# Weight folding in the first phase moved from the vector engine to the scalar engine, with the PE's fold and first gate matmuls placed later in the first trip

A Trainium2 kernel in raw Bass, reviewed for correctness before it was run.

## The reference

~~~python
import numpy as np
import jax
import jax.numpy as jnp
def _softmax(x, axis=-1):
    return jax.nn.softmax(x, axis=axis)
def _gelu(x):
    return jax.nn.gelu(x, approximate=True)
def _silu(x):
    return jax.nn.silu(x)
def _sigmoid(x):
    return jax.nn.sigmoid(x)
def _layernorm(x, axis=-1, eps=1e-05):
    m = jnp.mean(x, axis=axis, keepdims=True)
    v = jnp.var(x, axis=axis, keepdims=True)
    return (x - m) / jnp.sqrt(v + eps)
def _scatter_add(tgt, idx, src, axis=0):
    return tgt.at[idx].add(src)
def _segment_sum(src, seg, n):
    return jax.ops.segment_sum(src, seg, n)
kernel_name = 'mk_seq_postln_d1_jaxref_r8_57fcf7'
def setup_inputs(seed: int=0):
    np.random.seed(seed)
    _w = jnp.asarray
    def _L0_attn_setup():
        import jax, jax.numpy as jnp
        import numpy as np
        B, S, E = (2, 256, 128)
        INNER = 256
        NH = 4
        K = 4
        PH, PD = (64, 4)
        def _forward(x, W_up, conv_w, conv_b, Wq, Wk, Wv, W_ig, b_ig, W_fg, b_fg, norm_w, skip, W_down):
            Bx, Sx, _ = x.shape
            x_inner = x @ W_up
            x_mlstm, z = jnp.split(x_inner, 2, axis=-1)
            Kk = conv_w.shape[0]
            x_pad = jnp.pad(x_mlstm, ((0, 0), (Kk - 1, 0), (0, 0)))
            x_conv = sum((x_pad[:, i:i + Sx, :] * conv_w[i] for i in range(Kk))) + conv_b
            x_act = jax.nn.swish(x_conv)
            def headwise(t, W):
                H, o, d = W.shape
                return jnp.einsum('bshd,hod->bsho', t.reshape(Bx, Sx, H, d), W).reshape(Bx, Sx, H * o)
            q = headwise(x_act, Wq)
            k = headwise(x_act, Wk)
            v = headwise(x_mlstm, Wv)
            Dm = q.shape[-1]
            NHn = b_ig.shape[0]
            DH = Dm // NHn
            qh = q.reshape(Bx, Sx, NHn, DH).transpose(0, 2, 1, 3)
            kh = k.reshape(Bx, Sx, NHn, DH).transpose(0, 2, 1, 3)
            vh = v.reshape(Bx, Sx, NHn, DH).transpose(0, 2, 1, 3)
            if_in = jnp.concatenate([q, k, v], axis=-1)
            ig = (if_in @ W_ig + b_ig).transpose(0, 2, 1)[..., None]
            fg = (if_in @ W_fg + b_fg).transpose(0, 2, 1)[..., None]
            log_f = jax.nn.log_sigmoid(fg)
            lfc = jnp.concatenate([jnp.zeros((Bx, NHn, 1, 1), log_f.dtype), jnp.cumsum(log_f, axis=2)], axis=2)
            lfm = lfc - jnp.swapaxes(lfc, -2, -1)
            mask = jnp.tril(jnp.ones((Sx + 1, Sx + 1), bool))
            lfm = jnp.where(mask, lfm, -jnp.inf)[:, :, 1:, 1:]
            logD = lfm + jnp.swapaxes(ig, -2, -1)
            mD = jnp.max(logD, axis=-1, keepdims=True)
            Dmat = jnp.exp(logD - mD)
            C = jnp.einsum('bnsd,bntd->bnst', qh, kh) * DH ** (-0.5) * Dmat
            norm = jnp.maximum(jnp.abs(C.sum(-1, keepdims=True)), jnp.exp(-mD))
            h = jnp.einsum('bnst,bntd->bnsd', C / (norm + 1e-06), vh)
            mu = h.mean(-1, keepdims=True)
            var = ((h - mu) ** 2).mean(-1, keepdims=True)
            hn = ((h - mu) * jax.lax.rsqrt(var + 1e-06)).transpose(0, 2, 1, 3).reshape(Bx, Sx, Dm)
            hn = hn * norm_w
            h_state = (hn + skip * x_act) * jax.nn.swish(z)
            return h_state @ W_down
        key = jax.random.key(seed)
        ks = jax.random.split(key, 10)
        f = lambda k, shape, s=0.02: jax.random.normal(k, shape, jnp.float32) * s
        return dict(x=jax.random.normal(ks[0], (B, S, E), jnp.float32), W_up=f(ks[1], (E, 2 * INNER)), conv_w=f(ks[2], (K, INNER), 0.1), conv_b=jnp.zeros((INNER,), jnp.float32), Wq=f(ks[3], (PH, PD, PD), 0.3), Wk=f(ks[4], (PH, PD, PD), 0.3), Wv=f(ks[5], (PH, PD, PD), 0.3), W_ig=f(ks[6], (3 * INNER, NH), 0.01), b_ig=jnp.zeros((NH,), jnp.float32), W_fg=f(ks[7], (3 * INNER, NH), 0.01), b_fg=jnp.linspace(3.0, 6.0, NH).astype(jnp.float32), norm_w=jnp.ones((INNER,), jnp.float32), skip=jnp.ones((INNER,), jnp.float32), W_down=f(ks[8], (INNER, E)))
    _L0_attn_in = _L0_attn_setup()
    def _L0_ffn_setup():
        import jax, jax.numpy as jnp
        import numpy as np
        B, S, D, H, E, K = (2, 128, 128, 64, 16, 4)
        HS = 2 * H
        def silu(z):
            return z * jax.nn.sigmoid(z)
        key = jax.random.key(seed)
        ks = jax.random.split(key, 8)
        sc = lambda fan_in: 1.0 / np.sqrt(fan_in)
        x = jax.random.normal(ks[0], (B, S, D), jnp.float32)
        gate_w = jax.random.normal(ks[1], (E, D), jnp.float32) * sc(D)
        ws_in = jax.random.normal(ks[2], (D, HS), jnp.float32) * sc(D)
        vs_in = jax.random.normal(ks[3], (D, HS), jnp.float32) * sc(D)
        ws_out = jax.random.normal(ks[4], (HS, D), jnp.float32) * sc(HS)
        e_win = jax.random.normal(ks[5], (E, D, H), jnp.float32) * sc(D)
        e_vin = jax.random.normal(ks[6], (E, D, H), jnp.float32) * sc(D)
        e_wout = jax.random.normal(ks[7], (E, H, D), jnp.float32) * sc(H)
        return {'x': x, 'gate_w': gate_w, 'ws_in': ws_in, 'vs_in': vs_in, 'ws_out': ws_out, 'e_win': e_win, 'e_vin': e_vin, 'e_wout': e_wout}
    _L0_ffn_in = _L0_ffn_setup()
    _d = {'L0_attn_x': _L0_attn_in['x'], 'L0_attn_W_up': _L0_attn_in['W_up'], 'L0_attn_conv_w': _L0_attn_in['conv_w'], 'L0_attn_conv_b': _L0_attn_in['conv_b'], 'L0_attn_Wq': _L0_attn_in['Wq'], 'L0_attn_Wk': _L0_attn_in['Wk'], 'L0_attn_Wv': _L0_attn_in['Wv'], 'L0_attn_W_ig': _L0_attn_in['W_ig'], 'L0_attn_b_ig': _L0_attn_in['b_ig'], 'L0_attn_W_fg': _L0_attn_in['W_fg'], 'L0_attn_b_fg': _L0_attn_in['b_fg'], 'L0_attn_norm_w': _L0_attn_in['norm_w'], 'L0_attn_skip': _L0_attn_in['skip'], 'L0_attn_W_down': _L0_attn_in['W_down'], 'L0_ffn_gate_w': _L0_ffn_in['gate_w'], 'L0_ffn_ws_in': _L0_ffn_in['ws_in'], 'L0_ffn_vs_in': _L0_ffn_in['vs_in'], 'L0_ffn_ws_out': _L0_ffn_in['ws_out'], 'L0_ffn_e_win': _L0_ffn_in['e_win'], 'L0_ffn_e_vin': _L0_ffn_in['e_vin'], 'L0_ffn_e_wout': _L0_ffn_in['e_wout']}
    _x0 = _d['L0_attn_x']
    _d['L0_attn_x'] = jax.random.normal(jax.random.fold_in(jax.random.key(seed), 1), (8, 1024, 128), dtype=_x0.dtype)
    del _x0
    return _d
def reference(L0_attn_x, L0_attn_W_up, L0_attn_conv_w, L0_attn_conv_b, L0_attn_Wq, L0_attn_Wk, L0_attn_Wv, L0_attn_W_ig, L0_attn_b_ig, L0_attn_W_fg, L0_attn_b_fg, L0_attn_norm_w, L0_attn_skip, L0_attn_W_down, L0_ffn_gate_w, L0_ffn_ws_in, L0_ffn_vs_in, L0_ffn_ws_out, L0_ffn_e_win, L0_ffn_e_vin, L0_ffn_e_wout):
    def _L0_attn_ref(x, W_up, conv_w, conv_b, Wq, Wk, Wv, W_ig, b_ig, W_fg, b_fg, norm_w, skip, W_down):
        import jax, jax.numpy as jnp
        import numpy as np
        B, S, E = (2, 256, 128)
        INNER = 256
        NH = 4
        K = 4
        PH, PD = (64, 4)
        def _forward(x, W_up, conv_w, conv_b, Wq, Wk, Wv, W_ig, b_ig, W_fg, b_fg, norm_w, skip, W_down):
            Bx, Sx, _ = x.shape
            x_inner = x @ W_up
            x_mlstm, z = jnp.split(x_inner, 2, axis=-1)
            Kk = conv_w.shape[0]
            x_pad = jnp.pad(x_mlstm, ((0, 0), (Kk - 1, 0), (0, 0)))
            x_conv = sum((x_pad[:, i:i + Sx, :] * conv_w[i] for i in range(Kk))) + conv_b
            x_act = jax.nn.swish(x_conv)
            def headwise(t, W):
                H, o, d = W.shape
                return jnp.einsum('bshd,hod->bsho', t.reshape(Bx, Sx, H, d), W).reshape(Bx, Sx, H * o)
            q = headwise(x_act, Wq)
            k = headwise(x_act, Wk)
            v = headwise(x_mlstm, Wv)
            Dm = q.shape[-1]
            NHn = b_ig.shape[0]
            DH = Dm // NHn
            qh = q.reshape(Bx, Sx, NHn, DH).transpose(0, 2, 1, 3)
            kh = k.reshape(Bx, Sx, NHn, DH).transpose(0, 2, 1, 3)
            vh = v.reshape(Bx, Sx, NHn, DH).transpose(0, 2, 1, 3)
            if_in = jnp.concatenate([q, k, v], axis=-1)
            ig = (if_in @ W_ig + b_ig).transpose(0, 2, 1)[..., None]
            fg = (if_in @ W_fg + b_fg).transpose(0, 2, 1)[..., None]
            log_f = jax.nn.log_sigmoid(fg)
            lfc = jnp.concatenate([jnp.zeros((Bx, NHn, 1, 1), log_f.dtype), jnp.cumsum(log_f, axis=2)], axis=2)
            lfm = lfc - jnp.swapaxes(lfc, -2, -1)
            mask = jnp.tril(jnp.ones((Sx + 1, Sx + 1), bool))
            lfm = jnp.where(mask, lfm, -jnp.inf)[:, :, 1:, 1:]
            logD = lfm + jnp.swapaxes(ig, -2, -1)
            mD = jnp.max(logD, axis=-1, keepdims=True)
            Dmat = jnp.exp(logD - mD)
            C = jnp.einsum('bnsd,bntd->bnst', qh, kh) * DH ** (-0.5) * Dmat
            norm = jnp.maximum(jnp.abs(C.sum(-1, keepdims=True)), jnp.exp(-mD))
            h = jnp.einsum('bnst,bntd->bnsd', C / (norm + 1e-06), vh)
            mu = h.mean(-1, keepdims=True)
            var = ((h - mu) ** 2).mean(-1, keepdims=True)
            hn = ((h - mu) * jax.lax.rsqrt(var + 1e-06)).transpose(0, 2, 1, 3).reshape(Bx, Sx, Dm)
            hn = hn * norm_w
            h_state = (hn + skip * x_act) * jax.nn.swish(z)
            return h_state @ W_down
        return _forward(x, W_up, conv_w, conv_b, Wq, Wk, Wv, W_ig, b_ig, W_fg, b_fg, norm_w, skip, W_down)
    def _L0_ffn_ref(x, gate_w, ws_in, vs_in, ws_out, e_win, e_vin, e_wout):
        import jax, jax.numpy as jnp
        import numpy as np
        B, S, D, H, E, K = (2, 128, 128, 64, 16, 4)
        HS = 2 * H
        def silu(z):
            return z * jax.nn.sigmoid(z)
        b, s, d = x.shape
        T = b * s
        xf = x.reshape(T, d)
        g = jax.nn.sigmoid(xf @ gate_w.T)
        topv, topi = jax.lax.top_k(g, K)
        wn = topv / jnp.sum(topv, axis=-1, keepdims=True)
        combine = jnp.zeros_like(g).at[jnp.arange(T)[:, None], topi].add(wn)
        hin = jnp.einsum('td,edh->eth', xf, e_win)
        vin = jnp.einsum('td,edh->eth', xf, e_vin)
        h = silu(hin) * vin * combine.T[:, :, None]
        routed = jnp.einsum('eth,ehd->td', h, e_wout)
        shared = silu(xf @ ws_in) * (xf @ vs_in) @ ws_out
        return (shared + routed).reshape(b, s, d)
    x = L0_attn_x
    x = _layernorm(x + _L0_attn_ref(x, L0_attn_W_up, L0_attn_conv_w, L0_attn_conv_b, L0_attn_Wq, L0_attn_Wk, L0_attn_Wv, L0_attn_W_ig, L0_attn_b_ig, L0_attn_W_fg, L0_attn_b_fg, L0_attn_norm_w, L0_attn_skip, L0_attn_W_down), axis=-1)
    x = _layernorm(x + _L0_ffn_ref(x, L0_ffn_gate_w, L0_ffn_ws_in, L0_ffn_vs_in, L0_ffn_ws_out, L0_ffn_e_win, L0_ffn_e_vin, L0_ffn_e_wout), axis=-1)
    return x
_drawn_inputs = setup_inputs
def setup_inputs(seed=0):
    import zlib
    import numpy as np
    out = dict(_drawn_inputs(seed))
    spreads = {'L0_attn_conv_b': (0.0, 0.1),
     'L0_attn_b_ig': (0.0, 0.698),
     'L0_attn_norm_w': (1.0, 0.6),
     'L0_attn_skip': (1.0, 0.6)}
    factors = {'L0_attn_W_ig': 30.767, 'L0_attn_W_fg': 64.0}
    for name, (base, spread) in spreads.items():
        noise = np.random.default_rng([zlib.crc32(name.encode()), seed]).standard_normal(out[name].shape)
        drawn = base * np.exp(spread * noise) if base else spread * noise
        out[name] = jnp.asarray(drawn.astype(out[name].dtype))
    for name, factor in factors.items():
        out[name] = (out[name] * factor).astype(out[name].dtype)
    return out
~~~

## The kernel before

This version passed the check below.

Parts that the change does not touch are left out, as marked.

~~~python
from contextlib import ExitStack
import concourse.bass as bass
from concourse import mybir
F32 = mybir.dt.float32
F32R = mybir.dt.float32r
BF16 = mybir.dt.bfloat16
ALU = mybir.AluOpType
ACT = mybir.ActivationFunctionType
AX = mybir.AxisListType
P = 128
EPS_MIX = 1e-6
EPS_LN = 1e-5
NEG = -1e30
def mixer_moe_block(nc, x, W_up, conv_w, conv_b, Wq, Wk, Wv, W_ig, b_ig, W_fg, b_fg, norm_w, skip,
                    W_down, gate_w, ws_in, vs_in, ws_out, e_win, e_vin, e_wout, out):
    B, S, E = x.shape
    INNER = W_up.shape[1] // 2
    NH = b_ig.shape[0]
    DH = INNER // NH
    DV = DH + 1
    TAPS = conv_w.shape[0]
    HALO = TAPS - 1
    NP = INNER // P
    NX, _, HX = e_win.shape
    NJ = NX * HX // P
    TOPK = 4
    G = 512
    NC = G // P
    HALVES = S // G
    NG = B * HALVES
    CS = S // P
    R = B * NH
    QD = Wq.shape[1]
# ... lines 34 to 36 left out
    xact_d = nc.dram_tensor("xact_scratch", [NG, P, NP * G], F32).ap()
    xt_d = nc.dram_tensor("xt_scratch", [NG, P, G], F32).ap()
    max_d = nc.dram_tensor("max_scratch", [NG, NH, G], F32).ap()
    inter_d = nc.dram_tensor("inter_scratch", [NG, NH, G], F32).ap()
    decay_d = nc.dram_tensor("decay_scratch", [NH, B, CS], F32).ap()
    with ExitStack() as ctx:
        def sb(name, shape, dt=F32):
            return ctx.enter_context(nc.sbuf_tensor(name, shape, dt))
        def sem(name):
            return ctx.enter_context(nc.semaphore(name))
# ... lines 47 to 50 left out
        bank = [ctx.enter_context(nc.psum_tensor(f"bank{i}", [P, 512], F32)) for i in range(8)]
# ... lines 52 to 59 left out
        VB, VN, VS = TAPS, TAPS + 1, TAPS + 2
# ... lines 61 to 95 left out
        VEC_DMAS = 5
        MIXER_DMAS = 9
        FFN_DMAS = 6
        p1 = ExitStack()
        def sb1(name, shape, dt=F32):
            return p1.enter_context(nc.sbuf_tensor(name, shape, dt))
# ... lines 102 to 158 left out
        D = sb("D", [P, 2, 2, 2, NP, P])
        C = sb("C", [P, 2, 2, NP, P])
# ... lines 161 to 182 left out
        Y = sb("Y", [P, NC, E])
# ... lines 184 to 364 left out
        def _(pool):
            pool.memset(ident[:], 0.0).then_inc(pool_const, 1)
            pool.memset(ident_bf[:], 0.0).then_inc(pool_const, 1)
            pool.memset(block_mask[:], 1.0).then_inc(pool_const, 1)
            pool.memset(center[:], -1.0 / DH).then_inc(pool_const, 1)
            pool.memset(pair_rows[:], 0.0).then_inc(pool_const, 1)
            pool.memset(xm[:, 0, :, 0:HALO], 0.0).then_inc(pool_const, 1)
# ... lines 372 to 378 left out
            pool.affine_select(out=center[:, 0:DH], in_=center[:, 0:DH], compare_op=ALU.is_ge, fill=0.0,
                               base=DH - 1, pattern=[[0, DH]], channel_multiplier=-1).then_inc(pool_const, 1)
            pool.affine_select(out=center[:, DH:P], in_=center[:, DH:P], compare_op=ALU.is_ge, fill=0.0,
                               base=-DH, pattern=[[0, DH]], channel_multiplier=1).then_inc(pool_const, 1)
            pool.wait_ge(pool_const, 11)
            pool.affine_select(out=bm, in_=bm, compare_op=ALU.is_ge, fill=0.0, base=QD - 1,
# ... lines 385 to 413 left out
            for f in range(HALVES):
                pool.wait_ge(xact_stored[f], 16 * B)
                pool.wait_ge(xt_stored[f], 16 * B)
                pool.wait_ge(gate_out[f], B)
            pool.memset(vals[:, :, :, DH:DV], 1.0).then_inc(phase2_const, 1)
            masked = pool.to_reg(NEG)
            def args(g, kp):
# ... lines 421 to 439 left out
            def weigh_queries(g):
                pool.wait_ge(xa_in, 16 * (g + 1))
                pool.wait_ge(inter_in, 32 * (g + 1))
                prev(pool, u_mm[NC - 1], g)
                pool.tensor_tensor(qs[:], xa[:], inter_w[:], ALU.mult).then_inc(qs_done, 1)
            def mix(g, f):
                dec = decay[:].rearrange("p s (g k) -> p g k s", k=NC)[:, bass.ds(g, 1)].rearrange("p g k s -> p (g k) s")
                for k in range(NC):
# ... lines 448 to 451 left out
                    pool.tensor_tensor(kept[:], state[:], dec[:, k, :].unsqueeze(2).to_broadcast([P, NP, 2 * DV]),
                                       ALU.mult).then_inc(kept_done[k], 1)
                    if k == 0:
                        prev(pool, down_mm, g)
                        alone(pool)
                    if k < NP:
                        pool.tensor_scalar(mixed[:, k], xa[:, k], vecs[:, k, VS:VS + 1], None, ALU.mult
                                           ).then_inc(skip_done, 1)
                    if k in (1, 2) and not (isinstance(g, int) and g == NG - 1):
                        args(g + 1, k - 1)
                for kp in range(2):
# ... lines 463 to 466 left out
                    pool.wait_ge(rh_done, nth(g, 2, kp))
                    pool.tensor_tensor(hn[:, c].rearrange("p k (h d) -> p (k h) d", d=DH),
                                       u_sb[:, c].rearrange("p k h d -> p (k h) d")[:, :, 0:DH],
                                       r_h[:, c].rearrange("p k h -> p (k h)").unsqueeze(2).to_broadcast([P, 2 * NH, DH]),
                                       ALU.mult).then_inc(hn_done, 1)
                pool.wait_ge(ve1_done, g + 1)
                power(rs1[:], ve1[:], rs1_done)
                if f is not None:
                    ffn(f)
                if not (isinstance(g, int) and g == NG - 1):
                    weigh_queries(g + 1)
            def ffn(f):
# ... lines 479 to 485 left out
            pool.memset(state[:], 0.0).then_inc(phase2_const, 1)
            pool.memset(gext[:, :, NX:NX + TOPK], -1.0).then_inc(phase2_const, 1)
            pool.memset(half[:], -0.5).then_inc(phase2_const, 1)
            pool.memset(comb3[:], 0.0).then_inc(phase2_const, 1)
# ... lines 490 to 495 left out
        def _(act):
            def copy(dst, src):
                return act.activation(dst, src, ACT.Copy)
            def phase1_xact(b, f):
                if not (isinstance(b, int) and b == 0):
                    act.wait_ge(xact_stored[f], 16 * b)
                    act.wait_ge(gate_mm[f], b)
                for p in range(NP):
                    act.wait_ge(tap_done[f], b * NP * TAPS + HALO * NP + p + 1)
                    i = act.activation(xact[:, f, p], acc[:, f, p], ACT.Silu)
                i.then_inc(xact_done[f], 1)
            def phase1_xt(b, f):
                act.wait_ge(xt_mm[f], b + 1)
                if not (isinstance(b, int) and b == 0):
                    act.wait_ge(gate_x_mm[f], b)
                    act.wait_ge(xt_stored[f], 16 * b)
                copy(x_hi[:, f], bank[0][:])
                copy(x_t[:, f], bank[0][:]).then_inc(xt_out[f], 1)
            def phase1(b):
                first, last = isinstance(b, int) and b == 0, isinstance(b, int) and b == B - 1
                for f in range(HALVES):
                    if not first:
                        act.wait_ge(tap_done[f], b * NP * TAPS)
                    for p in range(NP):
                        act.wait_ge(up_mm[f], b * 2 * NP + p + 1)
                        copy(xm[:, f, p, HALO:], bank[1 + p][:]).then_inc(up_out[f], 1)
                    if f == 0:
                        phase1_xt(b, 1)
                    elif not last:
                        phase1_xt(b + 1, 0)
                    if f == 1:
                        phase1_xact(b, 0)
                    elif not first:
                        phase1_xact(b - 1, 1)
                    if f == 0:
                        act.wait_ge(up_out[0], b * 2 * NP + NP)
                        copy(xm[:, 1, :, 0:HALO], xm[:, 0, :, G:G + HALO]).then_inc(halo_done, 1)
                    for p in range(NP):
                        act.wait_ge(up_mm[f], b * 2 * NP + NP + p + 1)
                        act.activation(silu_z[:, p, bass.ds(b * S + f * G, G)], bank[3 + p][:], ACT.Silu
                                       ).then_inc(up_out[f], 1)
                    if not first:
                        phase1_gates(b - 1, f)
            def phase1_gates(b, f):
                act.wait_ge(gate_mm[f], b + 1)
                dst = gates[:, f * NC:(f + 1) * NC].rearrange("p k t r -> p (k t) r")[:, :, bass.ds(b * NH, NH)]
                copy(dst, bank[5 + f][:, 0:NC * 2 * NH].rearrange("p (k h) -> p k h", h=NH)).then_inc(gate_out[f], 1)
            def mix_front(g):
                for p in range(NP):
                    act.wait_ge(key_mm[p], g + 1)
                    prev(act, keytok_mm[1], g)
                    copy(keyT[:, p], bank[1 + p][:]).then_inc(key_out[p], 1)
                act.wait_ge(val_mm[0], g + 1)
                copy(vals[:, 0:2, :, 0:DH].rearrange("p k h d -> p (k h) d"),
                     bank[3][:].rearrange("p (q d) -> p q d", d=DH)).then_inc(val_out[0], 1)
            def decays(g):
                for q in range(4):
                    act.wait_ge(arg_masked, nth(g, 4, q))
                    d = D[:, q // 2, q % 2].rearrange("p k s t -> p (k s t)")
                    act.activation(d, d, ACT.Exp).then_inc(D_done, 1)
            def mix(g, f):
                if f is not None:
                    ffn_head(f)
                for j in range(NJ + 1):
                    if f is not None:
                        ffn_slot(f, j)
                    if j in U_SLOT:
                        k = U_SLOT[j]
                        act.wait_ge(u_mm[k], g + 1)
                        if k == 0:
                            prev(act, hn_done, g, 2)
                        copy(u_sb[:, k].rearrange("p h d -> p (h d)"), bank[3][:, 0:NH * DV]).then_inc(u_out[k], 1)
                        if k % 2:
                            c = slice(k - 1, k + 1)
                            act.wait_ge(u_out[k], g + 1)
                            if k == 1:
                                prev(act, ssq_done, g, 2)
                            else:
                                act.wait_ge(ssq_done, nth(g, 2, 0))
                            act.activation(sq[:].rearrange("p k h d -> p (k h) d"),
                                           u_sb[:, c].rearrange("p k h d -> p (k h) d")[:, :, 0:DH],
                                           ACT.Square).then_inc(sq_done, 1)
                last = isinstance(g, int) and g == NG - 1
                if not last:
                    decays(g + 1)
                if not last:
                    mix_front(g + 1)
            def ffn_head(f):
                act.wait_ge(yT_mm, f + 1)
                prev2(act, z2_done, f)
                copy(yT[:], bank[7][:]).then_inc(yT_out, 1)
                copy(yT_hi[:], bank[7][:]).then_inc(yT_hi_done, 1)
                act.wait_ge(logit_mm, f + 1)
                act.activation(ge[:].rearrange("p k e -> p (k e)"), bank[6][:, 0:NC * NX], ACT.Exp,
                               scale=-1.0).then_inc(ge_done, 1)
            def ffn_slot(f, j):
                if j == 2:
                    act.wait_ge(combT_mm, f + 1)
                    copy(combT[:], bank[6][0:3 * NX, 0:G // 2].bitcast(BF16)).then_inc(combT_out, 1)
                act.wait_ge(hin_mm, nth(f, NJ + 1, j))
                if j >= 2:
# ... lines 597 to 601 left out
                    ffn_slot(f, j)
            phase1_xt(0, 0)
            phase1(0)
            with act.Fori(1, B - 1) as b:
                phase1(b)
            phase1(B - 1)
            phase1_gates(B - 1, 0)
            phase1_xact(B - 1, 1)
            phase1_gates(B - 1, 1)
            act.wait_ge(row_mm, 1)
            for c in range(2):
                act.activation(abs_f[:, c * 512:(c + 1) * 512], bank[2 + c][0:R, :], ACT.Abs, bias=b_f[:]).then_inc(act_scan, 1)
            act.wait_ge(act_scan, 2)
            act.activation(exp_f[:], abs_f[:], ACT.Exp, scale=-1.0).then_inc(act_scan, 1)
            act.wait_ge(act_scan, 3)
            act.activation(log_f[:], exp_f[:], ACT.Ln, bias=1.0).then_inc(act_scan, 1)
            mix_front(0)
            for n, rows in ((9, rows_inter), (10, rows_decay), (11, rows_w)):
                act.wait_ge(dve_scan, n)
                act.activation(rows[:], rows[:], ACT.Exp).then_inc(act_scan, 1)
            act.wait_ge(dve_scan, 12)
            act.activation(rows_floor[:], rows_floor[:], ACT.Exp, scale=-1.0).then_inc(act_scan, 1)
            decays(0)
            groups(act, mix, ffn)
        @block.vector
        def _(dve):
            dve.wait_ge(up_w_in, 16)
            dve.tensor_copy(up_hi[:], w_up[:]).then_inc(up_split, 1)
            dve.wait_ge(up_split, 1)
            dve.tensor_tensor(up_lo[:], w_up[:], up_hi[:].bitcast(F32), ALU.subtract).then_inc(up_split, 1)
            dve.wait_ge(vec_mm, 1)
            dve.tensor_copy(vecs[:].rearrange("p s d -> p (s d)"), bank[7][:, 0:NP * 8]).then_inc(vec_out, 1)
            dve.wait_ge(vec_out, 1)
            def fold():
                dve.wait_ge(fold1_mm, 1)
                dve.tensor_scalar(w_key[:].rearrange("p s d -> p (s d)"), bank[5][:, 0:INNER], DH ** -0.5, None, ALU.mult)
                dve.tensor_copy(v_center[:].rearrange("p s d -> p (s d)"), bank[5][:, INNER:])
                dve.tensor_copy(w_up_t[:].rearrange("p s d -> p (s d)"), bank[6][:, 0:INNER])
                n8, small = 2 * NH * NP, bank[6][:, INNER:]
                dve.tensor_copy(g_act[:].rearrange("p s d -> p (s d)"), small[:, 0:n8])
                dve.tensor_copy(g_v[:].rearrange("p s d -> p (s d)"), small[:, n8:2 * n8])
                dve.tensor_copy(w_gate[:], small[:, 2 * n8:2 * n8 + NX]).then_inc(fold1_out, 1)
                dve.wait_ge(fold2_mm, 1)
                dve.tensor_copy(w_val[:], bank[7][:, 0:INNER])
                dve.tensor_copy(g_x[:], bank[7][:, INNER:INNER + 2 * NH]).then_inc(weights_ready, 1)
            def phase1(b):
                first = isinstance(b, int) and b == 0
                for f in range(HALVES):
                    for t in range(TAPS):
                        for p in range(NP):
                            a, src = acc[:, f, p], xm[:, f, p, t:t + G]
                            if t == 0:
                                dve.wait_ge(up_out[f], b * 2 * NP + p + 1)
                                if f == 1:
                                    dve.wait_ge(halo_done, b + 1)
                                if not first:
                                    dve.wait_ge(xact_done[f], b)
                                i = dve.tensor_scalar(a, src, vecs[:, p, 0:1], vecs[:, p, VB:VB + 1], ALU.mult, ALU.add)
                            else:
                                dve.wait_ge(tap_done[f], b * NP * TAPS + (t - 1) * NP + p + 1)
                                i = dve.scalar_tensor_tensor(a, src, vecs[:, p, t:t + 1], a, ALU.mult, ALU.add)
                            i.then_inc(tap_done[f], 1)
                    if first and f == 0:
                        fold()
            phase1(0)
            with dve.Fori(1, B) as b:
                phase1(b)
            for c in range(2):
                dve.wait_ge(act_scan, c + 1)
                dve.tensor_scalar(min_f[:, c * 512:(c + 1) * 512], bank[2 + c][0:R, :], b_f[:], 0.0, ALU.add, ALU.min
                                  ).then_inc(dve_scan, 1)
            dve.wait_ge(row_mm, 2)
            for c in range(2):
                dve.tensor_scalar(pre_i[:, c * 512:(c + 1) * 512], bank[c][0:R, :], b_i[:], None, ALU.add
                                  ).then_inc(dve_scan, 1)
            dve.wait_ge(dve_scan, 4)
            dve.wait_ge(act_scan, 4)
            dve.tensor_tensor_scan(lfc[:], min_f[:], log_f[:], 0.0, ALU.add, ALU.subtract).then_inc(dve_scan, 1)
            dve.wait_ge(dve_scan, 5)
            dve.tensor_tensor(rows_a[:], pre_i[:], lfc[:], ALU.subtract).then_inc(dve_scan, 1)
            dve.wait_ge(dve_scan, 6)
            dve.tensor_tensor_scan(run_max[:], rows_a[:], rows_a[:], -3e38, ALU.max, ALU.max).then_inc(dve_scan, 1)
            dve.memset(before[:, 0:1], NEG)
            dve.wait_ge(dve_scan, SCAN_MAX)
            ends = run_max[:].rearrange("r (c t) -> r c t", t=P)[:, :, P - 1]
            dve.tensor_copy(before[:, 1:CS], ends[:, 0:CS - 1]).then_inc(dve_scan, 1)
            chunks = lambda t: t[:].rearrange("r (c t) -> r c t", t=P)
            wide = lambda t: t.unsqueeze(2).to_broadcast([R, CS, P])
            dve.wait_ge(dve_scan, 8)
            dve.tensor_tensor(chunks(rows_inter), wide(before[:]), chunks(run_max), ALU.subtract).then_inc(dve_scan, 1)
            dve.tensor_tensor(rows_decay[:], before[:], ends, ALU.subtract).then_inc(dve_scan, 1)
            def back(i, dst):
                dve.wait_ge(back_mm, i + 1)
                d = dst[:].rearrange("p b f k h -> p b (f k) h")
                s = bank[4 + i][:, 0:CS * R].rearrange("p (c b h) -> p b c h", b=B, h=NH)
                if dst is floor_tok:
                    dve.tensor_scalar(d, s, EPS_MIX, None, ALU.add).then_inc(back_out, 1)
                else:
                    dve.tensor_copy(d, s).then_inc(back_out, 1)
# ... lines 701 to 709 left out
            def val_evac(g):
                dve.wait_ge(val_mm[1], g + 1)
                dve.tensor_copy(vals[:, 2:4, :, 0:DH].rearrange("p k h d -> p (k h) d"),
                                bank[0][:].rearrange("p (q d) -> p q d", d=DH)).then_inc(val_out[1], 1)
            def weigh_scores(g, kp):
                for par in range(2):
# ... lines 716 to 719 left out
                    dve.tensor_tensor(C[:, par].rearrange("p k s t -> p (k s t)"), bank[1 + par][:],
                                      D[:, kp, par].rearrange("p k s t -> p (k s t)"), ALU.mult
                                      ).then_inc(C_done[kp][par], 1)
            def weigh_keys(g, kp):
                dve.wait_ge(keytok_mm[kp], g + 1)
                dve.tensor_tensor(keys[:].rearrange("p k (h d) -> p (k h) d", d=DH),
                                  bank[0][:].rearrange("p (q d) -> p q d", d=DH),
                                  of_group(w_tok, g)[:, 2 * kp:2 * kp + 2, :].rearrange("p k h -> p (k h)")
                                  .unsqueeze(2).to_broadcast([P, 2 * NH, DH]), ALU.mult).then_inc(keytok_out[kp], 1)
            def update_state(g, k):
                dve.wait_ge(upd_mm[k], g + 1)
                dve.wait_ge(kept_done[k], g + 1)
                new = bank[0][:, 0:NP * 2 * DV].rearrange("p (s d) -> p s d", s=NP)
                for par in range(2):
                    r, c = slice(par * DH, (par + 1) * DH), slice(par * DV, (par + 1) * DV)
                    i = dve.tensor_tensor(state[r, :, c], kept[r, :, c], new[r, :, c], ALU.add)
                i.then_inc(state_done[k], 1)
            def head_scale(g, kp):
                c, now = slice(2 * kp, 2 * kp + 2), nth(g, 2, kp)
                dve.wait_ge(u_out[2 * kp + 1], g + 1)
                total = u_sb[:, c, :, DH]
                dve.scalar_tensor_tensor(nrm[:, c], total, -1.0, total, ALU.mult, ALU.max).then_inc(nrm_done[0], 1)
                dve.wait_ge(nrm_done[0], now)
                dve.scalar_tensor_tensor(nrm1[:, c], nrm[:, c], EPS_MIX, of_group(floor_tok, g)[:, c], ALU.add, ALU.max
                                         ).then_inc(nrm_done[1], 1)
                dve.wait_ge(nrm_done[1], now)
                dve.scalar_tensor_tensor(nrm2[:, c], nrm1[:, c], EPS_MIX, nrm1[:, c], ALU.mult, ALU.mult
                                         ).then_inc(nrm_done[2], 1)
                dve.wait_ge(sq_done, now)
# ... lines 749 to 751 left out
                dve.wait_ge(ssq_done, now)
                dve.scalar_tensor_tensor(var_h[:, c], ssq[:, c], 1.0 / DH, nrm2[:, c], ALU.mult, ALU.add
                                         ).then_inc(nrm_done[3], 1)
            def gate_heads(g):
                dve.wait_ge(skip_done, nth(g, NP, NP - 1))
                for p in range(NP):
                    dve.wait_ge(hnT_mm[p], g + 1)
                    dve.scalar_tensor_tensor(mixed[:, p], bank[1 + p][:], vecs[:, p, VN:VN + 1], mixed[:, p],
                                             ALU.mult, ALU.add).then_inc(mixed_done[p], 1)
                for p in range(NP):
                    dve.wait_ge(mixed_done[p], g + 1)
                    dve.tensor_tensor(mixed[:, p], mixed[:, p], silu_z[:, p, bass.ds(g * G, G)], ALU.mult
                                      ).then_inc(hs_done[p], 1)
            flat = lambda t: t[:].rearrange("p k e -> p (k e)")
            def statistics(g, src, st, mv, ve, st_s, mv_s, ve_s):
# ... lines 767 to 774 left out
                dve.wait_ge(mv_s, g + 1)
                dve.tensor_scalar(ve[:], mv[:, :, 1], EPS_LN, None, ALU.add).then_inc(ve_s, 1)
            def normalise(dst, src, mv, rs, s):
                for k in range(NC):
                    i = dve.tensor_scalar(dst[:, k], src[:, k], mv[:, k, 0:1], rs[:, k:k + 1], ALU.subtract, ALU.mult)
                i.then_inc(s, 1)
            def mixer_out(g):
# ... lines 782 to 818 left out
            def routing(f, part):
                def after(n):
                    dve.wait_ge(route, f * ROUTE + n)
                if part == 0:
                    dve.wait_ge(ge_done, f + 1)
                    dve.tensor_scalar(ge1[:], ge[:], 1.0, None, ALU.add).then_inc(route, 1)
                    after(1)
                    dve.reciprocal(gext[:, :, 0:NX], ge1[:]).then_inc(route, 1)
                elif part == 1:
                    after(2)
# ... lines 829 to 839 left out
                elif part == 2:
                    after(5)
                    dve.tensor_tensor(chosen[:], gext[:, :, 0:NX], rest[:, :, 0:NX], ALU.subtract).then_inc(route, 1)
                    after(6)
                    dve.tensor_reduce(csum[:], chosen[:], AX.X, ALU.add).then_inc(route, 1)
# ... lines 845 to 860 left out
            def ffn_slot(f, j):
                if j <= NJ:
# ... lines 863 to 866 left out
                    dst = h2 if j == 0 else h1
                    dve.tensor_tensor(dst[:, j % 2], s_in[:, j % 2], bank[5][:], ALU.mult).then_inc(h1_done, 1)
                if j >= 2:
                    dve.wait_ge(h1_done, nth(f, NJ + 1, j - 1))
                    dve.wait_ge(bc_mm, nth(f, NJ, j - 2))
                    dve.tensor_tensor(h2[:, (j - 1) % 2], h1[:, (j - 1) % 2], bank[6][:], ALU.mult).then_inc(h2_done, 1)
            def ffn_sum(f):
                dve.wait_ge(o_mm, f + 1)
# ... lines 875 to 881 left out
            def ffn(f):
                routing(f, 0)
                for j in range(NJ + 2):
                    ffn_slot(f, j)
                    if j == 0:
                        routing(f, 1)
                        routing(f, 2)
                    elif j == 1:
                        routing(f, 3)
                ffn_sum(f)
# ... lines 892 to 896 left out
        def _(pe):
            pe.wait_ge(pool_const, IDENT)
            def fold():
                pe.wait_ge(blocks_made, 1)
                pe.wait_ge(vec_out, 1)
                n8, small = 2 * NH * NP, bank[6][:, INNER:]
                for s in range(NP):
                    q, k, v = (qkv_block[:, m, s] for m in range(3))
                    c = slice(s * P, (s + 1) * P)
                    pe.matmul(bank[5][:, c], k, q, start=True, stop=True)
                    pe.matmul(bank[5][:, INNER + s * P:INNER + (s + 1) * P], v, center[:], start=True, stop=True)
                    pe.transpose(bank[6][:, c], w_up[:, c], ident[:])
                    c8 = slice(s * 2 * NH, (s + 1) * 2 * NH)
                    pe.matmul(small[:, c8], q, w_gates[:, s], start=True, stop=False)
                    pe.matmul(small[:, c8], k, w_gates[:, NP + s], start=False, stop=True)
                    pe.matmul(small[:, n8 + s * 2 * NH:n8 + (s + 1) * 2 * NH], v, w_gates[:, 2 * NP + s], start=True, stop=True)
                pe.transpose(small[:, 2 * n8:2 * n8 + NX], gate_rows[:], ident[0:NX, 0:NX]).then_inc(fold1_mm, 1)
                pe.wait_ge(fold1_out, 1)
                for s in range(NP):
                    pe.matmul(bank[7][:, s * P:(s + 1) * P], w_up_t[:, s], v_center[:, s], start=True, stop=True)
                for s in range(NP):
                    i = pe.matmul(bank[7][:, INNER:INNER + 2 * NH], w_up_t[:, s], g_v[:, s], start=(s == 0), stop=(s == NP - 1))
                i.then_inc(fold2_mm, 1)
            def gate_out_of(f, k):
                return bank[5 + f][:, k * 2 * NH:(k + 1) * 2 * NH], slice(k * P, (k + 1) * P)
            def phase1_gates_x(b, f):
                if isinstance(b, int) and b == 0:
                    pe.wait_ge(weights_ready, 1)
                else:
                    pe.wait_ge(gate_out[f], b)
                for k in range(NC):
                    o, c = gate_out_of(f, k)
                    i = pe.matmul(o, x_t[:, f, c], g_x[:], start=(k == 0), stop=False, skip_group_check=True)
                i.then_inc(gate_x_mm[f], 1)
            def phase1_gates(b, f):
                pe.wait_ge(xact_done[f], b + 1)
                for k in range(NC):
                    o, c = gate_out_of(f, k)
                    for p in range(NP):
                        i = pe.matmul(o, xact[:, f, p, c], g_act[:, p], start=False, stop=(p == NP - 1),
                                      skip_group_check=True)
                i.then_inc(gate_mm[f], 1)
            def phase1_xt(b, f):
                pe.wait_ge(x_loaded[f], 16 * (b + 1))
                if f:
                    pe.wait_ge(xt_out[0], b + 1)
                elif not (isinstance(b, int) and b == 0):
                    pe.wait_ge(xt_out[1], b)
                for k in range(NC):
                    i = pe.transpose(bank[0][:, k * P:(k + 1) * P], x_in[:, f, k], ident[:])
                i.then_inc(xt_mm[f], 1)
            def phase1_up(b, f, q):
                if f:
                    pe.wait_ge(up_out[0], b * 2 * NP + q + 1)
                elif not (isinstance(b, int) and b == 0):
                    pe.wait_ge(up_out[1], (b - 1) * 2 * NP + q + 1)
                hi, lo = (w[:, q * P:(q + 1) * P] for w in (up_hi, up_lo))
                pe.matmul(bank[1 + q][:], hi, x_hi[:, f], start=True, stop=False)
                pe.matmul(bank[1 + q][:], lo, x_hi[:, f], start=False, stop=False)
                if q == 0:
                    pe.wait_ge(x_lo_done[f], b + 1)
                pe.matmul(bank[1 + q][:], hi, x_lo[:, f], start=False, stop=True).then_inc(up_mm[f], 1)
            def phase1(b):
                first, last = isinstance(b, int) and b == 0, isinstance(b, int) and b == B - 1
                for f in range(HALVES):
                    if f == 0:
                        phase1_xt(b, 1)
                    elif not last:
                        phase1_xt(b + 1, 0)
                    pe.wait_ge(xt_out[f], b + 1)
                    for q in range(NP):
                        phase1_up(b, f, q)
                    if f == 1:
                        phase1_gates_x(b, 0)
                    elif not first:
                        phase1_gates_x(b - 1, 1)
                    for q in range(NP, 2 * NP):
                        phase1_up(b, f, q)
                    if not first:
                        phase1_gates(b - 1, f)
                    elif f == 0:
                        fold()
            phase1_xt(0, 0)
            pe.wait_ge(vec_in, 16 * VEC_DMAS)
            for s in range(NP):
                i = pe.transpose(bank[7][:, s * 8:(s + 1) * 8], rows[:, s * P:(s + 1) * P], ident[0:8, 0:8])
            i.then_inc(vec_mm, 1)
            pe.wait_ge(up_split, 2)
            phase1(0)
            with pe.Fori(1, B - 1) as b:
                phase1(b)
            phase1(B - 1)
            phase1_gates(B - 1, 0)
            phase1_gates_x(B - 1, 1)
            phase1_gates(B - 1, 1)
            def mix_front(g):
                pe.wait_ge(xa_in, 16 * (g + 1))
                for p in range(NP):
                    prev(pe, mixed_done[p], g)
                    pe.matmul(bank[1 + p][:], w_key[:, p], xa[:, p], start=True, stop=True).then_inc(key_mm[p], 1)
                pe.wait_ge(xT_in, 16 * (g + 1))
                prev(pe, y1_done, g)
                prev(pe, state_done[NC - 1], g)
                for i in range(2):
                    for k in range(2):
                        c = 2 * i + k
                        ins = pe.matmul(bank[3 if i == 0 else 0][:, k * INNER:(k + 1) * INNER],
                                        xT2[:, c * P:(c + 1) * P], w_val[:], start=True, stop=True)
                    ins.then_inc(val_mm[i], 1)
                scores(g, 0)
            def scores(g, kp):
                for p in range(NP):
                    if kp == 0:
                        pe.wait_ge(key_out[p], g + 1)
                    else:
                        pe.wait_ge(C_done[0][p], g + 1)
                for k in range(2):
                    c = slice((2 * kp + k) * P, (2 * kp + k + 1) * P)
                    for p in range(NP):
                        for par in range(2):
                            r = slice(par * DH, (par + 1) * DH)
                            i = pe.matmul(bank[1 + par][:, (k * NP + p) * P:(k * NP + p + 1) * P],
                                          keyT[r, p, c], xa[r, p, c], start=True, stop=True)
                            if k and p:
                                i.then_inc(score_mm[kp][par], 1)
            def key_tokens(g, kp):
                pe.wait_ge(state_done[1] if kp else val_out[1], g + 1)
                for k in range(2):
                    for p in range(NP):
                        i = pe.transpose(bank[0][:, k * INNER + p * P:k * INNER + (p + 1) * P],
                                         keyT[:, p, (2 * kp + k) * P:(2 * kp + k + 1) * P], ident[:])
                i.then_inc(keytok_mm[kp], 1)
            def chunk(g, k):
                kp, kk = k // 2, k % 2
                pe.wait_ge(u_out[k - 1] if k else val_out[0], g + 1)
                if k == 0:
                    if isinstance(g, int) and g == 0:
                        pe.wait_ge(phase2_const, 5)
                    pe.wait_ge(qs_done, g + 1)
# ... lines 1036 to 1078 left out
            def ffn_logits(f):
                pe.wait_ge(yT_out, f + 1)
                for k in range(NC):
                    i = pe.matmul(bank[6][:, k * NX:(k + 1) * NX], yT[:, k * P:(k + 1) * P], w_gate[:], start=True, stop=True)
                i.then_inc(logit_mm, 1)
            def ffn_in(f, j):
                for m, (done, free) in enumerate(((hin_mm, silu_done), (vin_mm, h1_done))):
                    if j:
                        pe.wait_ge(free, nth(f, NJ + 1, j - 1))
                    elif m == 0:
                        pe.wait_ge(yT_hi_done, f + 1)
                    o = bank[4 + m][:]
                    pe.matmul(o, in_hi[:, m, j], yT_hi[:], start=True, stop=False)
                    pe.matmul(o, in_lo[:, m, j], yT_hi[:], start=False, stop=False)
                    if j == 0 and m == 0:
                        pe.wait_ge(yT_lo_done, f + 1)
                    pe.matmul(o, in_hi[:, m, j], yT_lo[:], start=False, stop=True).then_inc(done, 1)
# ... lines 1096 to 1167 left out
PE_SLOT = {0: (("C", 0),), 1: (("C", 1), ("S", 1), ("K", 1)), 2: (("C", 2),), 3: (("C", 3),),
           6: (("H", None),), 8: (("D", 0),), 9: (("D", 1),)}
DVE_SLOT = {0: (("route", 1), ("S", 0), ("route", 2)), 1: (("S", 1), ("route", 3), ("C", 1), ("K", 1)), 2: (("S", 2), ("R", 0)),
            3: (("S", 3),), 4: (("R", 1),), 6: (("H", None),)}
U_SLOT = {0: 0, 1: 1, 2: 2, 3: 3}
IDENT = 8
CONSTS = 13
SCAN_MAX = 7
DVE_SCAN = 12
SCAN_INTER = 6
BACK = 3
ROUTE = 14
_INS = ['L0_attn_x', 'L0_attn_W_up', 'L0_attn_conv_w', 'L0_attn_conv_b', 'L0_attn_Wq', 'L0_attn_Wk', 'L0_attn_Wv',
# ... lines 1181 to 1183 left out
_OUTS = [((8, 1024, 128), 'float32')]
def kernel(**inputs):
# ... lines 1186 to 1191 left out
    for name in _INS:
        a = _np.ascontiguousarray(inputs[name])
        arrays[f"in_{name}_dram"] = a
        args.append(nc.dram_tensor(f"in_{name}_dram", a.shape, _mybir.dt.from_np(a.dtype), kind="ExternalInput").ap())
    for i, (shape, dtype) in enumerate(_OUTS):
        dt = _mybir.dt.from_np(_np.dtype(dtype))
        args.append(nc.dram_tensor(f"out_{i}_dram", shape, dt, kind="ExternalOutput").ap())
# ... lines 1199 to 1202 left out
~~~

## The change

The one-time folding of the projection weights leaves the vector engine, whose convolution taps limit the first phase. The scalar engine now evacuates the folded products from PSUM in two steps, `fold_parts` and `fold_products`, during the second half of trip 0. The PE issues `fold()` after the up-projections of that half and then the first gate matmuls that need the folded `g_x`. The vector engine can then run its taps for both halves of trip 0 without a break.

~~~diff
--- before.py
+++ after.py
@@ -526,8 +526,10 @@
                     if f == 1:
                         phase1_xact(b, 0)
                     elif not first:
                         phase1_xact(b - 1, 1)
+                    if first and f == 1:
+                        fold_parts()
                     if f == 0:
                         act.wait_ge(up_out[0], b * 2 * NP + NP)
                         copy(xm[:, 1, :, 0:HALO], xm[:, 0, :, G:G + HALO]).then_inc(halo_done, 1)
                     for p in range(NP):
@@ -535,8 +537,23 @@
                         act.activation(silu_z[:, p, bass.ds(b * S + f * G, G)], bank[3 + p][:], ACT.Silu
                                        ).then_inc(up_out[f], 1)
                     if not first:
                         phase1_gates(b - 1, f)
+                    elif f == 1:
+                        fold_products()
+            def fold_parts():
+                act.wait_ge(fold1_mm, 1)
+                act.activation(w_key[:].rearrange("p s d -> p (s d)"), bank[5][:, 0:INNER], ACT.Copy, scale=DH ** -0.5)
+                copy(v_center[:].rearrange("p s d -> p (s d)"), bank[5][:, INNER:])
+                copy(w_up_t[:].rearrange("p s d -> p (s d)"), bank[6][:, 0:INNER])
+                n8, small = 2 * NH * NP, bank[6][:, INNER:]
+                copy(g_act[:].rearrange("p s d -> p (s d)"), small[:, 0:n8])
+                copy(g_v[:].rearrange("p s d -> p (s d)"), small[:, n8:2 * n8])
+                copy(w_gate[:], small[:, 2 * n8:2 * n8 + NX]).then_inc(fold1_out, 1)
+            def fold_products():
+                act.wait_ge(fold2_mm, 1)
+                copy(w_val[:], bank[7][:, 0:INNER])
+                copy(g_x[:], bank[7][:, INNER:INNER + 2 * NH]).then_inc(weights_ready, 1)
             def phase1_gates(b, f):
                 act.wait_ge(gate_mm[f], b + 1)
                 dst = gates[:, f * NC:(f + 1) * NC].rearrange("p k t r -> p (k t) r")[:, :, bass.ds(b * NH, NH)]
                 copy(dst, bank[5 + f][:, 0:NC * 2 * NH].rearrange("p (k h) -> p k h", h=NH)).then_inc(gate_out[f], 1)
@@ -631,20 +648,8 @@
             dve.tensor_tensor(up_lo[:], w_up[:], up_hi[:].bitcast(F32), ALU.subtract).then_inc(up_split, 1)
             dve.wait_ge(vec_mm, 1)
             dve.tensor_copy(vecs[:].rearrange("p s d -> p (s d)"), bank[7][:, 0:NP * 8]).then_inc(vec_out, 1)
             dve.wait_ge(vec_out, 1)
-            def fold():
-                dve.wait_ge(fold1_mm, 1)
-                dve.tensor_scalar(w_key[:].rearrange("p s d -> p (s d)"), bank[5][:, 0:INNER], DH ** -0.5, None, ALU.mult)
-                dve.tensor_copy(v_center[:].rearrange("p s d -> p (s d)"), bank[5][:, INNER:])
-                dve.tensor_copy(w_up_t[:].rearrange("p s d -> p (s d)"), bank[6][:, 0:INNER])
-                n8, small = 2 * NH * NP, bank[6][:, INNER:]
-                dve.tensor_copy(g_act[:].rearrange("p s d -> p (s d)"), small[:, 0:n8])
-                dve.tensor_copy(g_v[:].rearrange("p s d -> p (s d)"), small[:, n8:2 * n8])
-                dve.tensor_copy(w_gate[:], small[:, 2 * n8:2 * n8 + NX]).then_inc(fold1_out, 1)
-                dve.wait_ge(fold2_mm, 1)
-                dve.tensor_copy(w_val[:], bank[7][:, 0:INNER])
-                dve.tensor_copy(g_x[:], bank[7][:, INNER:INNER + 2 * NH]).then_inc(weights_ready, 1)
             def phase1(b):
                 first = isinstance(b, int) and b == 0
                 for f in range(HALVES):
                     for t in range(TAPS):
@@ -660,10 +665,8 @@
                             else:
                                 dve.wait_ge(tap_done[f], b * NP * TAPS + (t - 1) * NP + p + 1)
                                 i = dve.scalar_tensor_tensor(a, src, vecs[:, p, t:t + 1], a, ALU.mult, ALU.add)
                             i.then_inc(tap_done[f], 1)
-                    if first and f == 0:
-                        fold()
             phase1(0)
             with dve.Fori(1, B) as b:
                 phase1(b)
             for c in range(2):
@@ -965,18 +968,19 @@
                         phase1_xt(b + 1, 0)
                     pe.wait_ge(xt_out[f], b + 1)
                     for q in range(NP):
                         phase1_up(b, f, q)
-                    if f == 1:
+                    if f == 1 and not first:
                         phase1_gates_x(b, 0)
                     elif not first:
                         phase1_gates_x(b - 1, 1)
                     for q in range(NP, 2 * NP):
                         phase1_up(b, f, q)
                     if not first:
                         phase1_gates(b - 1, f)
-                    elif f == 0:
+                    elif f == 1:
                         fold()
+                        phase1_gates_x(b, 0)
             phase1_xt(0, 0)
             pe.wait_ge(vec_in, 16 * VEC_DMAS)
             for s in range(NP):
                 i = pe.transpose(bank[7][:, s * 8:(s + 1) * 8], rows[:, s * P:(s + 1) * P], ident[0:8, 0:8])
~~~

## The check

The check is the build for the chip, then a run in the instruction-level simulator with its race detector on. The run must end, and the outputs must be finite and agree with the reference within bounds. The ways it can end:

A. it passes
B. a data race: two accesses to the same memory (SBUF, PSUM or DRAM) that nothing orders, a PSUM bank conflict among them
C. a semaphore race: a wait that different increments can meet, or an increment or clear that is not ordered with a wait and can change what the wait sees
D. deadlock or hang: instructions wait on each other for ever, whether the build finds the cycle, the simulator stops, or the run times out
E. NaN or inf turns up in an output or on the way
F. wrong values: finite, but they differ from the reference by more than the check allows
G. a read of memory that was never written or still holds another tile's data, or an access out of bounds
H. the build refuses the kernel: no space, an operand or instruction that the hardware rules do not allow, or a check of the builder such as low-precision accumulation
I. the chip stops the program with an error

## The review, before the run

Sizes: B = 8, S = 1024, G = 512, HALVES = 2, NP = 2, INNER = 256. In `phase1(0)`, `first` is true and `last` is false.

**Order on the scalar engine, trip 0, f = 1.**
1. It makes two copies into `xm`, so `up_out[1]` reaches 2.
2. It takes `elif not last: phase1_xt(b + 1, 0)`, which is `phase1_xt(1, 0)`.
3. It runs `phase1_xact(0, 0)`.
4. It runs the new `fold_parts()`.
5. It writes the two `silu_z` results.
6. It runs the new `fold_products()`.

Step 2 has b = 1, so it takes the branch with `act.wait_ge(gate_x_mm[f], b)`, which is `gate_x_mm[0] >= 1`. That wait protects `x_t[:, 0]`, which the gate matmul of trip 0 still has to read.

**Who raises `gate_x_mm[0]`.** Only the PE does, in `phase1_gates_x(0, 0)`. For b = 0 that function begins with `pe.wait_ge(weights_ready, 1)`. `weights_ready` now comes only from the last copy of `fold_products()`, which is step 6 and lies behind step 2 in the same in-order stream.

**Order on the PE, trip 0, f = 1.**
- `phase1_xt(1, 0)` needs `xt_out[1] >= 1`, which the f = 0 half supplied. `xt_mm[0]` becomes 2.
- The four `phase1_up` calls need `up_out[0]` at 1 to 4, all raised in the f = 0 half. `up_mm[1]` reaches 4.
- `fold()` issues its first products and raises `fold1_mm` to 1. It then stops at `pe.wait_ge(fold1_out, 1)`.

`fold1_out` comes from `fold_parts()`, which is step 4 and also behind step 2. `phase1_gates_x(0, 0)` comes after `fold()`.

The cycle is therefore closed. The scalar engine waits on `gate_x_mm[0]` (value 0, needs 1). The PE waits on `fold1_out` (value 0, needs 1). Each increment lies behind the other engine's wait. Moving `phase1_gates_x(0, 0)` ahead of `fold()` would not help, because it would then block on `weights_ready`.

The other engines cannot break the cycle. The vector engine finishes both halves of its trip-0 taps and stops in trip 1 on `up_out[0] >= 5`. Pool waits on `xact_stored` and `gate_out` totals that are never reached.

In the version before, the vector engine evacuated the fold after its f = 0 taps. `weights_ready` therefore did not depend on the scalar engine getting past `phase1_xt(1, 0)`.

**Checked and found safe, apart from the cycle.**
- Banks 5 and 6: the fold is their first use. The gate matmul that next writes bank 5 is behind `weights_ready`.
- Bank 7: the second products reuse it after `vec_out`, which `fold()` waits for, and after `fold1_out`.
- Increments on the last of several copies: the scalar queue is strict FIFO, and the existing `x_hi`/`x_t` pair relies on the same pattern.
- Gate calls for later trips: `if f == 1 and not first` / `elif not first` still gives `gates_x(b, 0)` and `gates_x(b - 1, 1)` once each. The total per half stays 8.
- Counts: `fold1_out` and `weights_ready` are each raised once and waited for at 1.
- Shapes and numerics: the slices are unchanged. `ACT.Copy` with `scale=DH ** -0.5` is 0.125, an exact scaling.
- PSUM access: ScalarE may read PSUM, and all outputs go to SBUF tensors.
- Race exposure before the stall: `fold()` still waits for `blocks_made` and `vec_out`, so nothing new runs unordered.

The place that deserves the least trust is the `phase1_xt(b + 1, 0)` prefetch, which sits ahead of `fold_parts()` in trip 0. The scalar engine would have to finish both fold steps before that prefetch.

Chances: A 2%, B 1%, C 1%, D 94%, E 0%, F 0%, G 1%, H 1%, I 0%.

Forecast: D

## The result

The version deadlocked.

~~~text
DeadlockException: Deadlock detected!
simulate(): machine quiescent with 39 timeline(s) still parked — deadlock:
  core 0 I-1082: parked on SemWait { wait: SyncWait { sync_type: semaphore, id: 125, ant_name: Some("up_out_0"), wait_mode: sem_ge_reg, wait_value: None, wait_reg: Some("DVE_tmp_1079") }, receive_overhead_ns: 11 }
  core 0 I-1982: parked on DeviceAcquire { device: Engine { engine: PE, component: WAIT_STAGE }, role: OTHER, parts: DeviceParts { mask: 65535, mode: 0 } }
  core 0 I-1982: parked on SemWait { wait: SyncWait { sync_type: semaphore, id: 110, ant_name: Some("fold1_out"), wait_mode: sem_ge_imm, wait_value: Some(1), wait_reg: None }, receive_overhead_ns: 29 }
  core 0 I-1983: parked on DeviceAcquire { device: Engine { engine: PE, component: WAIT_STAGE }, role: OTHER, parts: DeviceParts { mask: 65535, mode: 0 } }
  core 0 I-1984: parked on DeviceAcquire { device: Engine { engine: PE, component: WAIT_STAGE }, role: OTHER, parts: DeviceParts { mask: 65535, mode: 0 } }
  core 0 I-1985: parked on DeviceAcquire { device: Engine { engine: PE, component: WAIT_STAGE }, role: OTHER, parts: DeviceParts { mask: 65535, mode: 0 } }
  core 0 I-1987: parked on DeviceAcquire { device: Engine { engine: PE, component: WAIT_STAGE }, role: OTHER, parts: DeviceParts { mask: 65535, mode: 0 } }
  core 0 I-1988: parked on DeviceAcquire { device: Engine { engine: PE, component: WAIT_STAGE }, role: OTHER, parts: DeviceParts { mask: 65535, mode: 0 } }
  core 0 I-1989: parked on DeviceAcquire { device: Engine { engine: PE, component: WAIT_STAGE }, role: OTHER, parts: DeviceParts { mask: 65535, mode: 0 } }
  core 0 I-1990: parked on DeviceAcquire { device: Engine { engine: PE, component: WAIT_STAGE }, role: OTHER, parts: DeviceParts { mask: 65535, mode: 0 } }
  core 0 I-304: parked on SemWait { wait: SyncWait { sync_type: semaphore, id: 119, ant_name: Some("xt_out_0"), wait_mode: sem_ge_reg, wait_value: None, wait_reg: Some("Pool_tmp_301") }, receive_overhead_ns: 35 }
  core 0 I-306: parked on DeviceAcquire { device: Engine { engine: Pool, component: WAIT_STAGE }, role: OTHER, parts: DeviceParts { mask: 65535, mode: 0 } }
  core 0 I-307: parked on DeviceAcquire { device: Engine { engine: Pool, component: WAIT_STAGE }, role: OTHER, parts: DeviceParts { mask: 65535, mode: 0 } }
  core 0 I-578: parked on SemWait { wait: SyncWait { sync_type: semaphore, id: 136, ant_name: Some("gate_x_mm_0"), wait_mode: sem_ge_imm, wait_value: Some(1), wait_reg: None }, receive_overhead_ns: 4 }
[cut]
~~~

## The repair

A later version passed the same check. Against the failing version:

~~~diff
--- before.py
+++ after.py
@@ -515,37 +515,37 @@
                 first, last = isinstance(b, int) and b == 0, isinstance(b, int) and b == B - 1
                 for f in range(HALVES):
                     if not first:
                         act.wait_ge(tap_done[f], b * NP * TAPS)
                     for p in range(NP):
                         act.wait_ge(up_mm[f], b * 2 * NP + p + 1)
                         copy(xm[:, f, p, HALO:], bank[1 + p][:]).then_inc(up_out[f], 1)
                     if f == 0:
                         phase1_xt(b, 1)
-                    elif not last:
+                    elif not first and not last:
                         phase1_xt(b + 1, 0)
                     if f == 1:
                         phase1_xact(b, 0)
                     elif not first:
                         phase1_xact(b - 1, 1)
-                    if first and f == 1:
-                        fold_parts()
                     if f == 0:
                         act.wait_ge(up_out[0], b * 2 * NP + NP)
                         copy(xm[:, 1, :, 0:HALO], xm[:, 0, :, G:G + HALO]).then_inc(halo_done, 1)
                     for p in range(NP):
                         act.wait_ge(up_mm[f], b * 2 * NP + NP + p + 1)
                         act.activation(silu_z[:, p, bass.ds(b * S + f * G, G)], bank[3 + p][:], ACT.Silu
                                        ).then_inc(up_out[f], 1)
                     if not first:
                         phase1_gates(b - 1, f)
                     elif f == 1:
+                        fold_parts()
                         fold_products()
+                        phase1_xt(1, 0)
             def fold_parts():
                 act.wait_ge(fold1_mm, 1)
                 act.activation(w_key[:].rearrange("p s d -> p (s d)"), bank[5][:, 0:INNER], ACT.Copy, scale=DH ** -0.5)
                 copy(v_center[:].rearrange("p s d -> p (s d)"), bank[5][:, INNER:])
                 copy(w_up_t[:].rearrange("p s d -> p (s d)"), bank[6][:, 0:INNER])
                 n8, small = 2 * NH * NP, bank[6][:, INNER:]
                 copy(g_act[:].rearrange("p s d -> p (s d)"), small[:, 0:n8])
                 copy(g_v[:].rearrange("p s d -> p (s d)"), small[:, n8:2 * n8])
                 copy(w_gate[:], small[:, 2 * n8:2 * n8 + NX]).then_inc(fold1_out, 1)
~~~

## Which parts matter

Each of these was run through the same check:

- only the part of the repair at lines 524 to 524 (from `elif not last:`) of the failing version: deadlocked, as before
- only the part of the repair at lines 530 to 531 (from `if first and f == 1:`) of the failing version: deadlocked, as before
- only the part of the repair at lines 542 to 543 (from `fold_products()`) of the failing version: deadlocked, as before
- the repair without its part at lines 524 to 524 (from `elif not last:`) of the failing version: deadlocked, as before
- the repair without its part at lines 530 to 531 (from `if first and f == 1:`) of the failing version: failed with a data race ("RaceCondition: Single-core race (core 0) / WRITE(w_key) without proper synchronization with prior op WRITE(w_key) which is Activation instruction #14, but this WRITE is only synchronized with Activation instructions through #9. / Prior Instruction I-581 : ACT Activation wait:S[fold1_mm]>=1 out=[dt.float32@w_key_set:[[256, 128], [1, 256]]] in=[dt.float32@bank5_set:[[512, 128], [1, 256]], 0, 0.125, 0] func=ActivationFunctionType.Copy ")
- the repair without its part at lines 542 to 543 (from `fold_products()`) of the failing version: deadlocked, as before

## Why

**The fault.** In trip 0, half f = 1, the scalar engine's stream in `phase1(0)` holds these items in this order:

1. Two copies into `xm`.
2. `elif not last: phase1_xt(b + 1, 0)`, which is `phase1_xt(1, 0)`.
3. `phase1_xact(0, 0)`.
4. `fold_parts()`, which raises `fold1_out`.
5. The two `silu_z` activations.
6. `fold_products()`, which raises `weights_ready`.

For b = 1, item 2 contains `act.wait_ge(gate_x_mm[f], b)`, that is `gate_x_mm[0] >= 1`.

The PE's stream in the same half holds the transposes of `phase1_xt(1, 0)`, four `phase1_up` calls, `fold()`, then `phase1_gates_x(b, 0)`. Inside `fold()` stands `pe.wait_ge(fold1_out, 1)`. Only the `phase1_gates_x(0, 0)` after it can take `gate_x_mm[0]` to 1, and that call also waits for `weights_ready`.

So the scalar engine waits at item 2 for an increment that lies behind the PE's wait. The PE waits for an increment at item 4, behind the scalar engine's wait. The message shows both ends: I-578 parked on `gate_x_mm_0` with value 1, and I-1982 parked on `fold1_out` with value 1.

I-1082 waits on `up_out_0` through a register. Trip 0 raises `up_out[0]` to 4, and the first trip of the vector loop asks for 5. I-304, on Pool, waits on `xt_out_0`, which `phase1_xt(1, 0)` would have raised next. Both follow from the cycle.

Before the change, the vector engine evacuated the fold after its f = 0 taps. `weights_ready` therefore did not depend on the scalar engine passing item 2.

**The repair.** `elif not first and not last:` takes the prefetch out of its place in trip 0. `phase1_xt(1, 0)` after `fold_products()` puts it back behind both fold increments. The PE can then finish `fold()` and raise `gate_x_mm[0]`, and the wait that protects `x_t[:, 0]` stays in force. This cures the order and drops no synchronisation.

**The runs of parts.**

- Line 524 alone deadlocks. By the code this is a different stall: `phase1_xt(1, 0)` is then never issued, `xt_out[0]` stays at 1, and the PE's `phase1_xt(1, 1)` needs 2.
- The part at 530 to 531 alone removes `fold_parts()` and leaves the prefetch where it was. The part at 542 to 543 alone, and the repair without line 524, also leave the old prefetch ahead of the fold. All three deadlocked.
- Without 542 to 543, nothing raises `fold1_out` at all.
- Without 530 to 531, `fold_parts()` is issued twice. The second write of `w_key` races with the first, I-581. That write comes after the `silu_z` activations, so the scalar engine had passed the old stall.

Moving `fold_parts()` behind `silu_z` therefore does not break the cycle. Deleting it at 530 to 531 is needed only because 542 to 543 adds it again. By the code, a smaller repair would be line 524 plus `phase1_xt(1, 0)` after `fold_products()`, with `fold_parts()` left where it was (not run).

The deadlocked runs of parts print only their outcome, so where each of them parks is read from the code. The failing run's list is cut.

## On a chip

Yes, the program would hang on a chip: two in-order engine streams each wait on a semaphore that only the other can raise, and no timing changes that. This rests on the code and on the Trainium skill (Debugging Trainium Hangs), which names an unsatisfiable set of semaphore waits as a cause of kernel hangs; no chip run is shown.

## The review in hindsight

The review was right in its letter and in the mechanism. The deciding step was to list the scalar engine's trip-0, f = 1 work in issue order. It then noticed that "Step 2 has b = 1, so it takes the branch with `act.wait_ge(gate_x_mm[f], b)`". The argument of the prefetch, `b + 1`, is the integer 1 in trip 0, so the guard that skips the wait for b = 0 does not apply. Both semaphores it named, `gate_x_mm[0]` and `fold1_out`, are those of I-578 and I-1982. Its closing remark, that both fold steps must come before the prefetch, is the order the repair uses.

One detail was off. It said "Pool waits on `xact_stored` and `gate_out` totals that are never reached". The tool shows Pool parked on `xt_out_0`, so it had not come to those waits. Part of the Pool code before them is left out, and the point does not bear on the cycle. Its statement that the vector engine stops on `up_out[0] >= 5` agrees with the semaphore of I-1082, though the register's value is not printed.

## What to carry to other kernels

When one-time work moves from one engine to another, write out the new engine's stream in issue order. For each wait ahead of the moved work, ask whether its increment depends on that work. Calls for the next trip, such as `phase1_xt(b + 1, 0)`, deserve particular care, because they carry the waits of trip 1 into trip 0 and escape the guards for the first trip. When a call is moved, check that it is issued exactly once: by the code, leaving one out here starved a semaphore, and the run that issued `fold_parts()` twice raced on `w_key`.
